# A change to a kernel

A Trainium2 kernel in raw Bass. Each change is traced through the code before it is run; then its result is given, and at the end why.

## The inputs

From the reference program:

~~~python
kernel_name = 'mk_gnn_preln_d2_gnn_r32_714f70'
~~~

The reference program's inputs, by name, type and shape:

~~~text
x: float32 [3125, 128]
src: int32 [53125]
dst: int32 [53125]
L0_gnn_W_in: float32 [128, 128]
L0_gnn_b_in: float32 [128]
L0_gnn_W1: float32 [128, 256]
L0_gnn_b1: float32 [256]
L0_gnn_W2: float32 [256, 128]
L0_gnn_b2: float32 [128]
L0_gnn_clearance: float32 [1]
L1_gnn_W1: float32 [128, 128]
L1_gnn_b1: float32 [128]
L1_gnn_W2: float32 [128, 128]
L1_gnn_b2: float32 [128]
~~~

## The kernel

This version passes the check below. Parts that the changes do not touch are left out, as marked.

~~~python
from contextlib import ExitStack
import concourse.bass as bass
from concourse import mybir
F32 = mybir.dt.float32
F16 = mybir.dt.float16
I32 = mybir.dt.int32
BF16 = mybir.dt.bfloat16
ALU = mybir.AluOpType
ACT = mybir.ActivationFunctionType
AX = mybir.AxisListType
NODES = 3125
P = 128
FULL = NODES // P
LAST = NODES - FULL * P
TILES = FULL + 1
SHORT = TILES - 1
STACK = 64
EDGES = 53125
FEAT = 128
HID = 256
STEPS = 12
DT = 0.5
EPS = 1e-5
GROUP_TILES = 4
GROUPS = [(0, 4), (4, 4), (8, 4), (12, 4), (16, 4), (21, 4), (20, 1)]
NG = len(GROUPS)
TAIL = NG - 1
SPANS = [(k0 * P, min(nt * P, NODES - k0 * P)) for k0, nt in GROUPS]
K_ORDER = [(k, g) for g, (k0, nt) in enumerate(GROUPS[:TAIL]) for k in range(k0, k0 + nt) if k != SHORT]
K_ORDER += [(SHORT, TAIL - 1), (GROUPS[TAIL][0], TAIL)]
K_FIRST = [e for e in K_ORDER if e[0] != SHORT] + [e for e in K_ORDER if e[0] == SHORT]
FIRST_BANK = [7, 6, 0, 1, 2, 6, 7]
HEAD = 2 * GROUP_TILES
LAST_HEAD = GROUP_TILES
WIN = 5
WINDOWS = NODES // WIN
WQ = 125
WCOLS = WINDOWS // WQ
WROW = TILES * WIN
SLOTS = 128
CHUNK = EDGES // WQ
BANK_WIN = 4
BANKS = 3
BATCH = BANKS * BANK_WIN
BATCHES = WINDOWS // BATCH
RUN = 2
EVERY = 4
TURN_AT = [2 + EVERY * g for g in range(NG)]
PROD_AT = [b + EVERY // 2 for b in TURN_AT]
LO_AT = [b + 4 for b in PROD_AT]
ENTRY_BATCHES = (LO_AT[-1] + 2) // 2 * 2
EARLY_FROM = LO_AT[0] + 2
EARLY_TILES = 2
EARLY_PARTS = [(0, FULL), (0, min(EARLY_TILES * (BATCHES - ENTRY_BATCHES), FULL))]
assert EARLY_FROM + FULL <= ENTRY_BATCHES
PACK = 4096
LANES = 32
BLOCK = NODES // 5
HALVES = [(0, 313), (313, BLOCK - 313)]
SUB = 5
TURNS = CHUNK // SUB
OPEN = 1
SCRATCH = TILES * FEAT + 512 + 128 + 1024 + 256 + 512
SPLIT_TOP = 14
LN_SCALE = 2.0**11
ROW_BOUND = 12.0
def gnn_kernel(nc, x, src, dst, W_in, b_in, W1, b1, W2, b2, clearance, G1, gb1, G2, gb2, out):
    ctx = ExitStack()
    with ctx:
        def sb(name, shape, dt):
            return ctx.enter_context(nc.sbuf_tensor(name, shape, dt))
        def sem(name):
            return ctx.enter_context(nc.semaphore(name))
        rdeg_dram = nc.dram_tensor("rdeg_scratch", (NODES,), F32).ap()
        dinv_dram = nc.dram_tensor("dinv_scratch", (NODES,), F32).ap()
        deg_dram = nc.dram_tensor("deg_scratch", (NODES,), F32).ap()
        packed_dram = nc.dram_tensor("packed_scratch", (EDGES,), I32).ap()
        x2_dram = nc.dram_tensor("x2_scratch", (NODES, FEAT), F32).ap()
        rest_dram = nc.dram_tensor("rest_scratch", (TILES, P, NODES), F16).ap()
        adj_flat = sb("adj", [P, TILES * NODES + 1], F16)
        adj = adj_flat[:, 0:TILES * NODES].rearrange("p (k d) -> p k d", k=TILES)
        state = sb("state", [P, TILES, FEAT], F32)
        hi = sb("hi", [P, TILES, FEAT], F16)
        lo = sb("lo", [P, TILES, FEAT], F16)
        w_in = sb("w_in", [FEAT, FEAT], F32)
        w1 = sb("w1", [FEAT, HID], F32)
# ... lines 87 to 94 left out
        scratch = sb("scratch", [128, SCRATCH], F32)
        at = [0]
        def col(n):
            at[0] += n
            return cols[:, at[0] - n:at[0]]
        decay = col(1)
        keep = col(1)
# ... lines 102 to 125 left out
        row = scratch[:, 0:NODES]
        xload = scratch[:, 0:TILES * FEAT].rearrange("p (k f) -> p k f", f=FEAT)
        o = TILES * FEAT
        agg = [scratch[:, o:o + 512], scratch[:, o + 512:o + 640]]
# ... lines 130 to 135 left out
        act_out = scratch[:, o:o + 512]
# ... lines 137 to 182 left out
        o = [0]
        def place(n, like=room):
            o[0] += n
            return like[:, o[0] - n:o[0]]
# ... lines 187 to 189 left out
        first = place(1)
# ... lines 191 to 211 left out
        ps = ctx.enter_context(nc.psum_tensor("ps", [128, 8, 512], F32))
# ... lines 213 to 264 left out
        s_lo = sem("lo_ready")
        s_agg = sem("sums_over_edges_ready")
        s_aggT = sem("means_ready")
        s_hid = sem("hidden_products_ready")
        s_gelu = sem("gelu_ready")
# ... lines 270 to 294 left out
        s_t = sem("norm_rows_ready")
        s_z = sem("second_layer_rows_ready")
        c_hi = [sem(f"gcn{n}_hi_ready") for n in range(2)]
        c_lo = [sem(f"gcn{n}_split_ready") for n in range(2)]
        c_agg = [sem(f"gcn{n}_sums_ready") for n in range(2)]
        c_aggT = [sem(f"gcn{n}_sums_scaled") for n in range(2)]
        c_out = [sem(f"gcn{n}_products_ready") for n in range(2)]
        c_use = [sem(f"gcn{n}_rows_ready") for n in range(2)]
        s_pad = sem("short_tile_cleared")
        s_pair = sem("short_tile_paired")
        g_pair = sem("general_rest_paired")
        g_chain = sem("general_norm_chain")
        g_norms = sem("general_norms_ready")
        g_normso = sem("general_norms_stored")
        g_dcol = sem("general_norm_columns_loaded")
        g_apair = sem("general_short_tile_paired")
        s_dcol = sem("degree_norm_columns_loaded")
        s_diag = sem("loops_added")
        s_sq = sem("weight_squares_summed")
        s_sqT = sem("weight_squares_totalled")
        s_top = sem("second_scale_ready")
        s_res = sem("result_stored")
        block = ctx.enter_context(nc.Block())
        def rows(t, dram, g):
            k0, nt = GROUPS[g]
            k1 = min(k0 + nt, FULL)
            pairs = [(t[:, k0:k1, :], dram[k0 * P:k1 * P, :].rearrange("(k p) f -> p k f", p=P))]
            if k0 + nt == TILES:
                pairs.append((t[0:LAST, SHORT, :], dram[FULL * P:NODES, :]))
            return pairs
        def parts(g):
            return 2 if sum(GROUPS[g]) == TILES else 1
        def tiles_of(t, g):
            k0, nt = GROUPS[g]
            return t[:, k0:k0 + nt, :].rearrange("p k f -> p (k f)")
        def window_layout(a):
            return a.rearrange("(g q d) -> q g d", g=WCOLS, q=WQ)
        @block.sync
        def _(sp):
# ... lines 334 to 340 left out
            sp.dma_start(e_in_d[112:WQ, 0:CHUNK], d_v[112:WQ, :]).then_inc(s_dst, 16)
            with nc.allow_non_contiguous_dma("the first edge of the next row of each"):
                sp.dma_start(e_in_d[0:WQ - 1, CHUNK:CHUNK + 1], d_next[:, 0:1]).then_inc(s_dst, 16)
            sp.dma_start(e_in_s[0:112, :], s_v_[0:112, :]).then_inc(s_src, 16)
# ... lines 345 to 352 left out
            def store_norms(done):
                sp.dma_start(window_layout(rdeg_dram), rdeg[0:WQ, :].rearrange("p (g d) -> p g d", g=WCOLS)
                             ).then_inc(done, 16)
                sp.dma_start(window_layout(dinv_dram), dinv[0:WQ, :].rearrange("p (g d) -> p g d", g=WCOLS)
                             ).then_inc(done, 16)
            def load_norm_columns(done):
                with nc.allow_non_contiguous_dma("a column of one float per node"):
                    sp.dma_start(dinv_col[:, 0:FULL], dinv_dram[0:FULL * P].rearrange("(k p) -> p k", p=P)
                                 ).then_inc(done, 16)
                    sp.dma_start(dinv_col[0:LAST, SHORT:TILES],
                                 dinv_dram[FULL * P:NODES].rearrange("(k p) -> p k", p=LAST)).then_inc(done, 16)
            sp.wait_ge(s_norms, 1)
            store_norms(s_norms_out)
# ... lines 366 to 370 left out
            with sp.If(missed != 0):
# ... lines 372 to 383 left out
                sp.wait_ge(g_degs, 16 * (5 + OPEN))
                sp.dma_start(rest_dram[SHORT, STACK:P, :], rest_dram[SHORT, 0:STACK, :]).then_inc(g_pair, 16)
                sp.dma_start(deg[0:WQ, :].rearrange("p (g d) -> p g d", g=WCOLS), window_layout(deg_dram)
                             ).then_inc(g_degl, 16)
                sp.wait_ge(g_pair, 16)
                sp.dma_start(adj[STACK:P, SHORT, :], adj[0:STACK, SHORT, :]).then_inc(g_apair, 16)
                sp.wait_ge(g_norms, 1)
                store_norms(g_normso)
# ... lines 392 to 396 left out
            for g in range(NG + 2):
                if g < NG:
                    sp.wait_ge(s_aggT, (STEPS - 1) * NG + g + 1 + OPEN)
                    for sbuf, dram in rows(xload, x, g):
                        sp.dma_start(sbuf, dram).then_inc(s_xr[g], 16)
# ... lines 402 to 419 left out
        def _(pool):
            big = dict(allow_small_or_imprecise_dtypes=True)
            nc.gpsimd.memset(e_in_d[:, CHUNK:CHUNK + 1], 1 << 20)
            nc.gpsimd.memset(state[:, SHORT, :], 0.0).then_inc(s_pad, 1)
            nc.gpsimd.iota(thresholds, pattern=[[WIN, WINDOWS]], base=0, channel_multiplier=0, **big)
            nc.gpsimd.iota(chunk_d[:, CHUNK + 1:CHUNK + 2], pattern=[[0, 1]], base=0, channel_multiplier=CHUNK, **big)
# ... lines 426 to 473 left out
                def stream_rest(turn, g):
                    c0, n = SPANS[g]
                    with pool.Fori(0, TILES) as k:
                        pool.wait_ge(s_restu, (turn * NG + g) * TILES + k + OPEN)
                        pool.dma_start(rest_tile[:, 0:n],
                                       rest_dram[bass.ds(k, 1), :, c0:c0 + n].rearrange("k p d -> p (k d)")
                                       ).then_inc(s_rest[g], 16)
# ... lines 481 to 484 left out
        def _(pe):
# ... lines 486 to 492 left out
            for g in range(WCOLS):
                pe.wait_ge(s_keys, g + 1)
                nc.tensor.transpose(ps[:, g, 0:WQ], wedge[:, g, :], ident[0:WQ, 0:WQ]).then_inc(s_keysT, 1)
            def degree_counts():
                pe.wait_ge(s_steps, 1)
                for g in range(WCOLS):
                    for d in range(WIN + 1):
                        mm = nc.tensor.matmul(ps[0:WQ, 7, g * (WIN + 1) + d:g * (WIN + 1) + d + 1],
                                              steps16[d][:, g * WQ:(g + 1) * WQ], ones16[:, 0:1], start=True, stop=True)
                mm.then_inc(s_counted, 1)
            def degree_total():
                pe.wait_ge(s_deg, 1)
                nc.tensor.matmul(ps[0:1, 7, 64:65], deg_sum[0:WQ, :], ones_col[0:WQ, :], start=True, stop=True
                                 ).then_inc(s_degsum, 1)
            def entry_transpose(g):
                k0, nt = GROUPS[g]
                pe.wait_ge(s_y, g + 1)
                if g >= 1:
                    pe.wait_ge(s_upd, g)
                for i in range(nt):
                    mm = nc.tensor.transpose(ps[:, 6, i * P:(i + 1) * P], state[:, k0 + i, :], ident[:, :])
                mm.then_inc(s_yT, 1)
            def entry_product(g, part):
                k0, nt = GROUPS[g]
                if part == 1:
                    for i in range(nt // 2, nt):
                        mm = nc.tensor.matmul(ps[:, 6, i * FEAT:(i + 1) * FEAT], yT[g % 2][:, i, :], w_in[:, :],
                                              start=False, stop=(i == nt - 1))
                    mm.then_inc(s_e, 1)
                    return
                pe.wait_ge(s_b_in, 64)
                pe.wait_ge(s_terms, 1)
                pe.wait_ge(s_yTc, g + 1)
                nc.tensor.matmul(ps[:, 6, 0:nt * FEAT], bias_ones,
                                 bias_terms.rearrange("p (o f) -> p o f", o=1).broadcast_to((terms, nt, FEAT)),
                                 start=True, stop=False)
                for i in range(nt // 2):
                    nc.tensor.matmul(ps[:, 6, i * FEAT:(i + 1) * FEAT], yT[g % 2][:, i, :], w_in[:, :],
                                     start=False, stop=False)
            def window(buf, w, bank, place):
                b, i_ = w // RUN, w % RUN
                target = bank[:, 0:BANK_WIN * WROW].rearrange("p (k c) -> p k c", k=TILES)
                return nc.tensor.matmul(target[:, :, place * WIN:(place + 1) * WIN], Lb[buf][:, b, :, i_],
                                        Rb[buf][:, b, :, i_].rearrange("p (k d) -> p k d", d=WIN),
                                        start=True, stop=True)
            def multiply(u, i):
                pe.wait_ge(s_lr[u], i + 1)
                pe.wait_ge(s_ev[u], i + OPEN)
                for w in range(BATCH):
                    mm = window(u, w, ps[:, 3 * u + w // BANK_WIN, :], w % BANK_WIN)
                mm.then_inc(s_mm[u], 1)
            def first_sums(g, part):
                c0, n = SPANS[g]
                for at in range(*part):
                    k = K_FIRST[at][0]
                    for values in (hi, lo):
                        if values is hi or k != SHORT:
                            mm = nc.tensor.matmul(ps[:, FIRST_BANK[g], 0:n], values[:, k, :], adj[:, k, c0:c0 + n],
                                                  start=(at == 0 and values is hi), stop=(k == SHORT))
                return mm
            for b in range(ENTRY_BATCHES):
                multiply(b % 2, b // 2)
                if b == 1:
                    degree_counts()
                if b == 4:
                    degree_total()
                if b in TURN_AT:
                    entry_transpose(TURN_AT.index(b))
                if b in PROD_AT:
                    entry_product(PROD_AT.index(b), 0)
                if b - 1 in PROD_AT:
                    entry_product(PROD_AT.index(b - 1), 1)
                if EARLY_FROM <= b < EARLY_FROM + FULL:
                    place = b - EARLY_FROM
                    if place == 0:
                        pe.wait_ge(s_flag, 1)
                    pe.wait_ge(s_lo, K_FIRST[place][1] + 1)
                    first_sums(0, (place, place + 1))
            pe.wait_ge(s_lo, NG)
            for b in range(ENTRY_BATCHES, BATCHES):
                multiply(b % 2, b // 2)
                for place in range((b - ENTRY_BATCHES) * EARLY_TILES, (b - ENTRY_BATCHES + 1) * EARLY_TILES):
                    if place < FULL:
                        first_sums(1, (place, place + 1))
            pe.wait_ge(s_last[0], 1)
            pe.wait_ge(s_ev[0], BATCHES // 2 + OPEN)
            window(0, 0, ps[:, 0, :], 0).then_inc(s_last[1], 1)
            missed = pe.value_load(flag[0:1, 0:1], min_val=0, max_val=1)
            with pe.If(missed != 0):
                pe.wait_ge(s_last[2], 1)
                for g in range(2):
                    if EARLY_PARTS[g][1]:
                        c0, n = SPANS[g]
                        nc.tensor.matmul(ps[:, FIRST_BANK[g], 0:n], hi[:, 0, :], adj[:, 0, c0:c0 + n],
                                         start=False, stop=True)
                pe.wait_ge(g_conv, 1)
                def tile_sum(j, number, left):
                    first = (j * (TILES + 1) + number) * TURNS
                    pe.wait_ge(g_ready, first + 1)
                    for b, (c0, n) in enumerate(HALVES):
                        nc.tensor.matmul(ps[:, b, 0:n], g_zero, c625[:, c0:c0 + n], start=True, stop=False)
                    with pe.Fori(0, TURNS) as c:
                        pe.wait_ge(g_ready, first + c + 1)
                        for s in range(SUB):
                            for b, (c0, n) in enumerate(HALVES):
                                mm = nc.tensor.matmul(ps[:, b, 0:n], left(s), gR[:, s, c0:c0 + n],
                                                      start=False, stop=False)
                        mm.then_inc(g_done, 1)
                    for b, (c0, n) in enumerate(HALVES):
                        mm = nc.tensor.matmul(ps[:, b, 0:n], g_zero, c625[:, c0:c0 + n], start=False, stop=True)
                    mm.then_inc(g_tile, 1)
                with pe.Fori(0, 5) as j:
                    with pe.Fori(0, TILES) as k:
                        pe.wait_ge(g_kept, j * TILES + k + OPEN)
                        pe.wait_ge(g_degk, j + OPEN)
                        tile_sum(j, k, lambda s: gL[:, s, :])
                    pe.wait_ge(g_kept, j * TILES + TILES + OPEN)
                    tile_sum(j, TILES, lambda s: g_one)
                pe.wait_ge(g_degk, 5 + OPEN)
                for g in range(2):
                    if EARLY_PARTS[g][1]:
                        first_sums(g, EARLY_PARTS[g])
                pe.wait_ge(g_apair, 16)
            def add_rest(turn, g, bank, r):
                n = SPANS[g][1]
                pe.wait_ge(s_rest[g], (turn * TILES + r + 1) * 16)
                nc.tensor.matmul(bank, hi[:, bass.ds(r, 1), :].rearrange("p k f -> p (k f)"), rest_tile[:, 0:n],
                                 start=False, stop=False)
                nc.tensor.matmul(bank, lo[:, bass.ds(r, 1), :].rearrange("p k f -> p (k f)"), rest_tile[:, 0:n],
                                 start=False, stop=False).then_inc(s_restu, 1)
            def edge_sums(turn, g, split, first, part=(0, TILES)):
                c0, n = SPANS[g]
                bank = ps_agg[2 if g == TAIL else g % 2][:, 0:n]
                his, los = split
                def product(values, k, is_first, is_last):
                    return nc.tensor.matmul(bank, values[:, k, :], adj[:, k, c0:c0 + n], start=is_first, stop=is_last)
                for at in range(*part):
                    k, owner = K_ORDER[at]
                    if g == 0 and owner == 0:
                        if at == 0:
                            pe.wait_ge(his, first + 1)
                            for i in range(GROUP_TILES):
                                product(hi, K_ORDER[i][0], i == 0, False)
                            pe.wait_ge(los, first + 1)
                            for i in range(GROUP_TILES):
                                mm = product(lo, K_ORDER[i][0], False, False)
                        continue
                    if g == 0:
                        pe.wait_ge(los, first + owner + 1)
                        if k == SHORT:
                            pe.wait_ge(s_pair, 16)
                    if k == K_ORDER[-1][0]:
                        with pe.If(missed != 0):
                            with pe.Fori(0, TILES) as r:
                                add_rest(turn, g, bank, r)
                    product(hi, k, at == 0, False)
                    if k != SHORT:
                        mm = product(lo, k, False, k == K_ORDER[-1][0])
                return mm
            pe.wait_ge(s_last[2], 1)
            pe.wait_ge(s_w, 16 * 8)
            def hidden(t, g):
                n = SPANS[g][1]
                pe.wait_ge(s_aggT, t * NG + g + 1 + OPEN)
                pe.wait_ge(s_gelu, t * 2 * NG + (2 * g if g < TAIL else 0) + OPEN)
                for h in range(2):
                    nc.tensor.matmul(ps_hid_tail[h] if g == TAIL else ps_hid[h][:, 0:n], w1[:, h * FEAT:(h + 1) * FEAT],
                                     agg[g == TAIL][:, 0:n], start=True, stop=True).then_inc(s_hid, 1)
            def outputs(t, g):
                nt = GROUPS[g][1]
                pe.wait_ge(s_gelu, t * 2 * NG + 2 * g + 2 + OPEN)
                pe.wait_ge(s_tanh, t * NG + (g if g < TAIL else 0) + OPEN)
                for i in range(nt):
                    for h in range(2):
                        mm = nc.tensor.matmul(ps_out[g == TAIL][:, i * FEAT:(i + 1) * FEAT],
                                              hid[g == TAIL][:, h, i * P:(i + 1) * P], w2[:, h, :],
                                              start=(h == 0), stop=(h == 1))
                mm.then_inc(s_out, 1)
            def step(t, last):
                for g in range(NG):
                    if g == 0:
                        edge_sums(t, 0, (s_hi, s_lo), t * NG, (HEAD, TILES)).then_inc(s_agg, 1)
                    else:
                        pe.wait_ge(s_aggT, t * NG + g - 1 + OPEN)
                        edge_sums(t, g, (s_hi, s_lo), t * NG).then_inc(s_agg, 1)
                    if g >= 2:
                        outputs(t, g - 2)
                    if g >= 1:
                        hidden(t, g - 1)
                hidden(t, TAIL)
                pe.wait_ge(s_aggT, t * NG + TAIL - 1 + OPEN)
                if last:
                    pe.wait_ge(s_diag, 1)
                    edge_sums(STEPS, 0, (c_hi[0], c_lo[0]), 0, (0, LAST_HEAD))
                else:
                    edge_sums(t + 1, 0, (s_hi, s_lo), (t + 1) * NG, (0, HEAD))
                outputs(t, TAIL - 1)
                outputs(t, TAIL)
            def first_step():
                def rest_and_short(g):
                    c0, n = SPANS[g]
                    bank = ps[:, FIRST_BANK[g], 0:n]
                    with pe.If(missed != 0):
                        with pe.Fori(0, TILES) as r:
                            add_rest(0, g, bank, r)
                    first_sums(g, (FULL, TILES)).then_inc(s_agg, 1)
                if EARLY_PARTS[1][1] < FULL:
                    first_sums(1, (EARLY_PARTS[1][1], FULL))
                first_sums(2, (0, FULL))
                pe.wait_ge(s_pair, 16)
                for g in range(3):
                    rest_and_short(g)
                for g in range(3, NG):
                    if g == 3:
                        first_sums(g, (0, HEAD))
                        hidden(0, 0)
                        first_sums(g, (HEAD, FULL))
                    else:
                        first_sums(g, (0, FULL))
                    rest_and_short(g)
                    outputs(0, g - 3)
                    hidden(0, g - 2)
                edge_sums(1, 0, (s_hi, s_lo), NG, (0, GROUP_TILES))
                outputs(0, TAIL - 2)
                hidden(0, TAIL - 1)
                hidden(0, TAIL)
                edge_sums(1, 0, (s_hi, s_lo), NG, (GROUP_TILES, HEAD))
                outputs(0, TAIL - 1)
                outputs(0, TAIL)
            first_step()
            with pe.Fori(1, STEPS - 1) as t:
                step(t, False)
            step(STEPS - 1, True)
            for layer in range(2):
                def product(g):
                    nt = GROUPS[g][1]
                    pe.wait_ge(c_aggT[layer], g + 1)
                    if 0 < g < TAIL:
                        pe.wait_ge(c_use[layer], g)
                    for i in range(nt):
                        mm = nc.tensor.matmul(ps_out[g == TAIL][:, i * FEAT:(i + 1) * FEAT],
                                              agg[g == TAIL][:, i * P:(i + 1) * P], wg[:, layer, :],
                                              start=True, stop=True)
                    mm.then_inc(c_out[layer], 1)
                if layer == 0:
                    pe.wait_ge(s_diag, 2)
                    for part in ((0, LAST_HEAD, 12), (1, 0, 12), (0, 12, 20), (1, 12, 20)):
                        edge_sums(STEPS, part[0], (c_hi[0], c_lo[0]), 0, part[1:])
                for g in range(NG):
# ... lines 742 to 745 left out
                    edge_sums(STEPS + layer, g, (c_hi[layer], c_lo[layer]), 0,
                              (20 if layer == 0 and g < 2 else 0, TILES)).then_inc(c_agg[layer], 1)
                    if g >= 1:
                        product(g - 1)
                    if layer == 0 and g == 3:
                        pe.wait_ge(s_sq, 1)
                        nc.tensor.matmul(ps[:, 7, 0:1], ones_all, top[:, 0:1], start=True, stop=True).then_inc(s_sqT, 1)
                product(TAIL)
        @block.scalar
        def _(act):
            def split_hi(group, state_count, factor):
                act.wait_ge(s_upd, state_count)
                nc.scalar.activation(tiles_of(hi, group), tiles_of(state, group), ACT.Copy, scale=factor
                                     ).then_inc(s_hi, 1)
            for done in (*s_ev, s_gelu, s_tanh):
# ... lines 761 to 777 left out
            def slot_edges(g):
                act.wait_ge(s_keysT, g + 1)
                nc.scalar.activation(edge_i[:, g * WQ:(g + 1) * WQ], ps[:, g, 0:WQ], ACT.Relu).then_inc(s_edge, 1)
            def slot_keys(g):
                act.wait_ge(s_bits, g + 1)
                q = slice(g * WQ, (g + 1) * WQ)
                nc.scalar.activation(key_l[:, q], row_i[:, q], ACT.Copy)
                nc.scalar.activation(key_r[:, q], lane_i[:, q], ACT.Copy).then_inc(s_kc, 1)
            act.wait_ge(s_ident, 2)
            nc.scalar.activation(root[:, 0:1], ones_col, ACT.Sqrt)
# ... lines 788 to 794 left out
            def entry_copy(g):
                nt = GROUPS[g][1]
                act.wait_ge(s_yT, g + 1)
                if g >= 2:
                    act.wait_ge(s_e, g - 1)
                nc.scalar.activation(yT[g % 2][:, 0:nt, :], ps[:, 6, 0:nt * P].rearrange("p (k f) -> p k f", f=P),
                                     ACT.Relu).then_inc(s_yTc, 1)
            def entry_tanh(g):
                act.wait_ge(s_e, g + 1)
                nc.scalar.activation(tiles_of(state, g), ps[:, 6, 0:GROUPS[g][1] * FEAT], ACT.Tanh).then_inc(s_upd, 1)
            def evict(u, i):
                act.wait_ge(s_mm[u], i + 1 + OPEN)
                nc.scalar.activation(
                    adj[:, :, bass.ds((i * 2 + u) * BATCH * WIN, BATCH * WIN)].rearrange(
                        "p k (b c) -> p b k c", b=BANKS),
                    ps[:, 3 * u:3 * u + 3, 0:BANK_WIN * WROW].rearrange(
                        "p b (k c) -> p b k c", k=TILES), ACT.Copy).then_inc(s_ev[u], 1)
            for b in range(ENTRY_BATCHES):
                evict(b % 2, b // 2)
                if b == 4:
                    act.wait_ge(s_deg1, 1)
                    nc.scalar.activation(root[0:WQ, :], root[0:WQ, :], ACT.Sqrt).then_inc(s_sqrt, 1)
                if b in TURN_AT:
                    entry_copy(TURN_AT.index(b))
                if b - 1 in PROD_AT:
                    entry_tanh(PROD_AT.index(b - 1))
                    split_hi(PROD_AT.index(b - 1), PROD_AT.index(b - 1) + 1, first_scale)
            with act.Fori(ENTRY_BATCHES // 2, BATCHES // 2) as i:
                for u in range(2):
                    evict(u, i)
            act.wait_ge(s_last[1], 1)
            nc.scalar.activation(
                adj[:, :, NODES - WIN:NODES],
                ps[:, 0, 0:BANK_WIN * WROW].rearrange("p (k c) -> p k c", k=TILES)[:, :, 0:WIN],
                ACT.Copy).then_inc(s_last[2], 1)
            act.wait_ge(s_last[2], 1)
            act.dma_start(adj[STACK:P, SHORT, :], adj[0:STACK, SHORT, :]).then_inc(s_pair, 16)
            def gelu(t, g):
                n = SPANS[g][1]
                act.wait_ge(s_out, t * NG + (g if g < TAIL else 0) + OPEN)
                for h in range(2):
                    act.wait_ge(s_hid, t * 2 * NG + 2 * g + (2 if g == TAIL else h + 1) + OPEN)
                    nc.scalar.activation(hid[g == TAIL][:, h, 0:n],
                                         ps_hid_tail[h] if g == TAIL else ps_hid[h][:, 0:n], ACT.Gelu,
                                         bias=b1c[:, h:h + 1], scale=now_unscale
                                         ).then_inc(s_gelu, 1)
            def tanh(t, g):
                n = GROUPS[g][1] * FEAT
                act.wait_ge(s_bias, t * NG + g + 1)
                act.wait_ge(s_upd, (t + 1) * NG + g)
                nc.scalar.activation(act_out[:, 0:n], ps_out[g == TAIL][:, 0:n], ACT.Tanh
                                     ).then_inc(s_tanh, 1)
            def next_hi(t, g):
                split_hi(g, (t + 1) * NG + g + 1, next_scale[:, :])
            def step(t, last):
                def norm_hi(g):
                    act.wait_ge(s_t, g + 1)
                    nc.scalar.activation(tiles_of(hi, g), tiles_of(state, g), ACT.Relu).then_inc(c_hi[0], 1)
                act.wait_ge(s_now, t + 1)
                for g in range(1, TAIL):
                    if g >= 2:
                        tanh(t, g - 2)
                    gelu(t, g - 1)
                act.wait_ge(s_agg, (t + 1) * NG)
                if last:
                    for g in range(3):
# ... lines 861 to 869 left out
                    norm_hi(6)
                else:
                    for g in range(4):
                        next_hi(t, g)
# ... lines 874 to 883 left out
            for g in range(3):
                tanh(0, g)
                gelu(0, g + 1)
            act.wait_ge(s_agg, NG)
            next_hi(0, 0)
            next_hi(0, 1)
# ... lines 890 to 911 left out
        def _(dve):
            chain = [0]
            def link(ins):
                chain[0] += 1
                ins.then_inc(s_v, 1)
                dve.wait_ge(s_v, chain[0])
            V = nc.vector
# ... lines 919 to 941 left out
            def power_of_two(dst_, inverse, src_):
                link(V.tensor_scalar(dst_.bitcast(I32), src_.bitcast(I32), 0x7F800000, None, ALU.bitwise_and))
                link(V.tensor_scalar(inverse.bitcast(I32), dst_.bitcast(I32), -1.0, float(254 << 23),
                                     ALU.mult, ALU.add))
# ... lines 946 to 958 left out
            def row_statistics(g):
                k0, nt = GROUPS[g]
                for k in range(k0, k0 + nt):
                    last_ = V.bn_stats(stats[:, k, :], state[:, k, :])
                return last_
            def variances():
                for k in range(TILES):
                    last_ = V.bn_aggr(mv[:, k, :], stats[:, k, :])
                link(last_)
                return V.tensor_scalar(ln_b[:, :], mv[:, :, 1], EPS, None, ALU.add)
            def key_group(g):
                dve.wait_ge(s_wedges[g], 16)
                V.tensor_scalar(wedge[:, g, :], wedge_i[:, g, :], wbase[:, g:g + 1], float(LANES * 1023), ALU.subtract,
                                ALU.min).then_inc(s_keys, 1)
            def key_fields(g):
                dve.wait_ge(s_edge, g + 1)
                q = slice(g * WQ, (g + 1) * WQ)
                V.tensor_scalar(row_i[:, q], edge_i[:, q], P - 1, None, ALU.bitwise_and)
                V.tensor_scalar(lane_i[:, q], edge_i[:, q], 7, None, ALU.arith_shift_right).then_inc(s_bits, 1)
# ... lines 978 to 986 left out
            def degree_steps():
                dve.wait_ge(s_kc, WCOLS)
                for d in range(WIN + 1):
                    last_ = V.tensor_scalar(steps16[d], key_r, float(LANES * d + 1), None, ALU.is_ge)
                last_.then_inc(s_steps, 1)
            def degrees():
                dve.wait_ge(s_counted, 1)
                sums = ps[0:WQ, 7, 0:WCOLS * (WIN + 1)].rearrange("p (g d) -> p g d", d=WIN + 1)
                link(V.tensor_copy(root[0:WQ, :].rearrange("p (g d) -> p g d", d=WIN), sums[:, :, 1:WIN + 1]))
                link(V.tensor_tensor(deg[0:WQ, :].rearrange("p (g d) -> p g d", d=WIN), sums[:, :, 0:WIN],
                                     root[0:WQ, :].rearrange("p (g d) -> p g d", d=WIN), ALU.subtract))
                V.tensor_reduce(deg_sum[0:WQ, :], deg[0:WQ, :], AX.X, ALU.add).then_inc(s_deg, 1)
                V.tensor_scalar(root[0:WQ, :], deg[0:WQ, :], 1.0, None, ALU.add).then_inc(s_deg1, 1)
                link(V.tensor_scalar(rdeg[0:WQ, :], deg[0:WQ, :], 1.0, None, ALU.max))
                link(V.reciprocal(rdeg[0:WQ, :], rdeg[0:WQ, :]))
            def norm_factors():
                dve.wait_ge(s_std, 1)
                link(V.reciprocal(ln_a[:, :], ln_a[:, :]))
                V.scalar_tensor_tensor(out=ln_b[:, :], in0=mv[:, :, 0], scalar=-1.0, in1=ln_a[:, :], op0=ALU.mult,
                                       op1=ALU.mult).then_inc(s_ln, 1)
            def lo_of(group, values, factor):
                k0, nt = GROUPS[group]
                k1 = min(k0 + nt, FULL)
                op = ALU.max if factor is None else ALU.mult
                if k1 < k0 + nt:
                    V.scalar_tensor_tensor(out=hi[STACK:P, SHORT, :], in0=values[0:STACK, SHORT, :],
                                           scalar=0.0 if factor is None else factor[0:STACK, :],
                                           in1=hi[0:STACK, SHORT, :], op0=op, op1=ALU.subtract)
                return V.scalar_tensor_tensor(out=lo[:, k0:k1, :], in0=values[:, k0:k1, :],
                                              scalar=0.0 if factor is None else factor,
                                              in1=hi[:, k0:k1, :], op0=op, op1=ALU.subtract)
            def split_lo(group, hi_count, factor):
                dve.wait_ge(s_hi, hi_count)
                lo_of(group, state, factor).then_inc(s_lo, 1)
            def bias_of(row_, nt):
                return bias[:, row_:row_ + 1, :].broadcast_to((P, nt, FEAT))
            def one_hots(u, first_window, nw):
                b, w = max(nw // RUN, 1), min(nw, RUN)
                for buf, keys, counts in ((Lb[u], key_l, count_l), (Rb[u], key_r, count_r)):
                    m = buf.shape[2]
                    k_ = keys[:, bass.ds(first_window, nw)].rearrange("p (b o w) -> p b o w", o=1, w=w)
                    c_ = counts[:, :, 0:w].rearrange("p (o i) w -> p o i w", o=1)
                    last_ = V.tensor_tensor(buf[:, 0:b, :, 0:w], c_.broadcast_to((128, b, m, w)),
                                            k_.broadcast_to((128, b, m, w)), ALU.is_equal)
                return last_
            def batch(u, i):
                dve.wait_ge(s_mm[u], i + OPEN)
                one_hots(u, (i * 2 + u) * BATCH, BATCH).then_inc(s_lr[u], 1)
            dve.wait_ge(s_counts, 1)
            for b in range(ENTRY_BATCHES):
                dve.wait_ge(s_kc, min(b * BATCH + BATCH - 1, WINDOWS - 1) // WQ + 1)
                batch(b % 2, b // 2)
                if b == 0:
# ... lines 1040 to 1052 left out
            with dve.Fori(ENTRY_BATCHES // 2, BATCHES // 2) as i:
                for u in range(2):
                    batch(u, i)
            dve.wait_ge(s_mm[0], BATCHES // 2 + OPEN)
            one_hots(0, WINDOWS - 1, 1).then_inc(s_last[0], 1)
            missed = dve.value_load(flag[0:1, 0:1], min_val=0, max_val=1)
            with dve.If(missed != 0):
# ... lines 1060 to 1069 left out
                def turns(j, number, with_left):
                    first_turn = (j * (TILES + 1) + number) * TURNS
                    with dve.Fori(0, TURNS) as c:
                        dve.wait_ge(g_conv, j * per_block + number + 2)
                        dve.wait_ge(g_done, first_turn + c + OPEN)
                        for s in range(SUB):
                            at_ = bass.ds(c * SUB + s, 1)
                            if with_left:
                                V.tensor_scalar(gL[:, s, :], c625[:, 0:128], e_sk[:, at_], None, ALU.is_equal)
                            last_ = V.tensor_scalar(gR[:, s, :], c625, e_dst[:, at_], None, ALU.is_equal)
                        last_.then_inc(g_ready, 1)
                    dve.wait_ge(g_tile, j * (TILES + 1) + number + 1)
                per_block = TILES + 2
                with dve.Fori(0, 5) as j:
                    V.tensor_copy(e_sk, e_src).then_inc(g_conv, 1)
                    with dve.Fori(0, TILES) as k:
                        turns(j, k, True)
                        dve.wait_ge(g_store, (j * TILES + k + OPEN) * 16)
                        for b, (c0, n_) in enumerate(HALVES):
                            last = V.tensor_copy(g_rest[:, c0:c0 + n_], ps[:, b, 0:n_])
                        last.then_inc(g_restk, 1)
                        dve.wait_ge(g_restk, j * TILES + k + 1)
                        for b, (c0, n_) in enumerate(HALVES):
                            last = V.tensor_tensor(
                                adj[:, bass.ds(k, 1), bass.ds(j * BLOCK + c0, n_)].rearrange("p k d -> p (k d)"),
                                ps[:, b, 0:n_], g_rest[:, c0:c0 + n_], ALU.subtract)
                        last.then_inc(g_kept, 1)
                        V.tensor_scalar(e_sk, e_sk, -float(P), None, ALU.add).then_inc(g_conv, 1)
                    turns(j, TILES, False)
                    dve.wait_ge(g_degs, (j + OPEN) * 16)
                    for b, (c0, n_) in enumerate(HALVES):
                        last = V.tensor_copy(g_deg[:, c0:c0 + n_], ps[0:1, b, 0:n_])
                    last.then_inc(g_degk, 1)
                    V.tensor_scalar(e_dst, e_dst, -float(BLOCK), None, ALU.add).then_inc(g_conv, 1)
                dve.wait_ge(g_degl, 16)
                number = [0]
                def then(ins):
                    number[0] += 1
                    ins.then_inc(g_chain, 1)
                    dve.wait_ge(g_chain, number[0])
                half_, y_ = root[0:WQ, :], dinv[0:WQ, :]
                then(V.tensor_scalar(rdeg[0:WQ, :], deg[0:WQ, :], 1.0, None, ALU.max))
                then(V.reciprocal(rdeg[0:WQ, :], rdeg[0:WQ, :]))
                then(V.tensor_scalar(deg[0:WQ, :], deg[0:WQ, :], 1.0, None, ALU.add))
                then(V.tensor_scalar(half_.bitcast(I32), deg[0:WQ, :].bitcast(I32), 1, None, ALU.arith_shift_right))
                then(V.tensor_scalar(y_.bitcast(I32), half_.bitcast(I32), -1.0, float(0x5F3759DF), ALU.mult, ALU.add))
                for _ in range(4):
                    then(V.tensor_tensor(half_, y_, y_, ALU.mult))
                    then(V.scalar_tensor_tensor(out=half_, in0=half_, scalar=-0.5, in1=deg[0:WQ, :], op0=ALU.mult,
                                                op1=ALU.mult))
                    then(V.scalar_tensor_tensor(out=y_, in0=half_, scalar=1.5, in1=y_, op0=ALU.add, op1=ALU.mult))
                V.memset(hid[0][0:1, 0:1, 0:1], 0.0).then_inc(g_norms, 1)
                dve.wait_ge(g_dcol, 32)
            dve.wait_ge(s_last[2], 1)
            V.memset(hid[0][:, :, SPANS[TAIL - 1][1]:512], 0.0)
            link(V.memset(agg[0][:, SPANS[TAIL - 1][1]:512], 0.0))
            dve.wait_ge(s_norms_in, 16)
            dve.wait_ge(s_dcol, 32)
            def means(t, g, first=False):
                c0, n_ = SPANS[g]
                dve.wait_ge(s_agg, t * NG + g + 1)
                dve.wait_ge(s_hid, t * 2 * NG + (2 * g if g < TAIL else 0) + OPEN)
                source = ps[:, FIRST_BANK[g], :] if first else ps_agg[2 if g == TAIL else g % 2]
                V.tensor_tensor(agg[g == TAIL][:, 0:n_], source[:, 0:n_],
                                row[:, c0:c0 + n_], ALU.mult).then_inc(s_aggT, 1)
            def add_bias(t, g):
                nt = GROUPS[g][1]
                dve.wait_ge(s_out, t * NG + g + 1 + OPEN)
                p_ = ps_out[g == TAIL][:, 0:nt * FEAT].rearrange("p (k f) -> p k f", f=FEAT)
                V.tensor_tensor(p_, p_, bias_of(1, nt), ALU.add).then_inc(s_bias, 1)
            def update(t, g):
                n_ = GROUPS[g][1] * FEAT
                dve.wait_ge(s_tanh, t * NG + g + 1 + OPEN)
                V.scalar_tensor_tensor(out=tiles_of(state, g), in0=tiles_of(state, g), scalar=now_keep,
                                       in1=act_out[:, 0:n_], op0=ALU.mult, op1=ALU.add).then_inc(s_upd, 1)
            def next_lo(t, g):
                split_lo(g, (t + 1) * NG + g + 1, next_scale[:, :])
            def step_scales(t):
                dve.wait_ge(s_hi, (t + 1) * NG)
                dve.wait_ge(s_lo, (t + 1) * NG)
                V.tensor_scalar(now_unscale, unscale[:, bass.ds(t, 1)], 1.0, None, ALU.mult)
                V.tensor_scalar(next_scale, scale[:, bass.ds(t + 1, 1)], 1.0, None, ALU.mult).then_inc(s_now, 1)
            def step(t, last):
                step_scales(t)
                if last:
                    last_step()
                    return
                for g in range(TAIL):
                    if g >= 2:
# ... lines 1159 to 1178 left out
            def add_loops(g):
                k0, nt = GROUPS[g]
                k1 = min(k0 + nt, FULL)
                diag = adj_flat[:, k0 * span:k1 * span].rearrange("p (k r) -> p k r", r=span)[:, :, 0:P]
                last_ = V.tensor_tensor(diag, diag, ident[:, :].rearrange("p (o d) -> p o d", o=1).broadcast_to((P, k1 - k0, P)),
                                        ALU.add)
                if k1 < k0 + nt:
                    for p0 in (0, STACK):
                        corner = adj_flat[p0:p0 + LAST, FULL * span:FULL * span + LAST]
                        last_ = V.tensor_tensor(corner, corner, ident[p0:p0 + LAST, p0:p0 + LAST], ALU.add)
                last_.then_inc(s_diag, 1)
# ... lines 1190 to 1221 left out
            def norm_rows(g):
                k0, nt = GROUPS[g]
                dve.wait_ge(s_fac, 1 if g < 3 else 2 if g < 5 else 3)
                dve.wait_ge(s_x2o[g], 16 * parts(g))
                for k in range(k0, k0 + nt):
                    last_ = V.tensor_scalar(state[:, k, :], state[:, k, :], ln_a[:, k:k + 1], ln_b[:, k:k + 1],
                                            ALU.mult, ALU.add)
                last_.then_inc(s_t, 1)
            def norm_lo(g):
                dve.wait_ge(s_t, g + 1)
                dve.wait_ge(c_hi[0], g + 1)
                lo_of(g, state, None).then_inc(c_lo[0], 1)
# ... lines 1234 to 1271 left out
            def first_step():
                step_scales(0)
                means(0, 0, True)
                means(0, 1, True)
                for g in range(3):
                    add_bias(0, g)
                    update(0, g)
                    means(0, g + 2, True)
                dve.wait_ge(s_now, 1)
                next_lo(0, 0)
                add_bias(0, 3)
                next_lo(0, 1)
                update(0, 3)
                means(0, 5, True)
                means(0, 6, True)
                add_bias(0, 4)
                next_lo(0, 2)
                update(0, 4)
                next_lo(0, 3)
                next_lo(0, 4)
                add_bias(0, 5)
                update(0, 5)
                add_bias(0, 6)
                update(0, 6)
                next_lo(0, 5)
                dve.wait_ge(s_hi, 2 * NG)
                V.tensor_copy(now_keep, keep)
                next_lo(0, 6)
# ... lines 1300 to 1303 left out
            for layer in range(2):
                def scaled(g):
                    c0, n_ = SPANS[g]
                    dve.wait_ge(c_agg[layer], g + 1)
                    if layer == 0:
                        dve.wait_ge(s_dinv[g], 16)
                    if 0 < g < TAIL:
                        dve.wait_ge(c_out[layer], g)
                    V.tensor_tensor(agg[g == TAIL][:, 0:n_], ps_agg[2 if g == TAIL else g % 2][:, 0:n_],
                                    row[:, c0:c0 + n_], ALU.mult).then_inc(c_aggT[layer], 1)
                def rows_out(g):
                    k0, nt = GROUPS[g]
# ... lines 1316 to 1335 left out
                def next_layer_lo(g):
                    dve.wait_ge(c_hi[1], g + 1)
                    lo_of(g, state, top[:, 2:3]).then_inc(c_lo[1], 1)
# ... lines 1339 to 1371 left out
_INS = ["x", "src", "dst", "L0_gnn_W_in", "L0_gnn_b_in", "L0_gnn_W1", "L0_gnn_b1", "L0_gnn_W2", "L0_gnn_b2",
        "L0_gnn_clearance", "L1_gnn_W1", "L1_gnn_b1", "L1_gnn_W2", "L1_gnn_b2"]
_OUTS = [((NODES, FEAT), "float32")]
def kernel(**inputs):
# ... lines 1376 to 1381 left out
    for name in _INS:
        a = _np.ascontiguousarray(inputs[name])
        arrays[f"in_{name}_dram"] = a
        args.append(nc.dram_tensor(f"in_{name}_dram", a.shape, _mybir.dt.from_np(a.dtype), kind="ExternalInput").ap())
    for i, (shape, dtype) in enumerate(_OUTS):
        dt = _mybir.dt.from_np(_np.dtype(dtype))
        args.append(nc.dram_tensor(f"out_{i}_dram", shape, dt, kind="ExternalOutput").ap())
# ... lines 1389 to 1393 left out
~~~

## The check

Each version is built for the chip and then run in the instruction-level simulator with its race detector on. The run must end, and the outputs must be finite and agree with the reference within bounds. A version can fail by a data race, a semaphore race, a deadlock, NaN or inf, wrong values, a read of memory that it has not written, or a refusal by the build. The simulator fills memory that was never written with NaN and refuses most reads of bytes that still belong to an earlier tile.

## Change 1, to the kernel above

~~~diff
--- before.py
+++ after.py
@@ -29,7 +29,8 @@
 K_ORDER = [(k, g) for g, (k0, nt) in enumerate(GROUPS[:TAIL]) for k in range(k0, k0 + nt) if k != SHORT]
 K_ORDER += [(SHORT, TAIL - 1), (GROUPS[TAIL][0], TAIL)]
 K_FIRST = [e for e in K_ORDER if e[0] != SHORT] + [e for e in K_ORDER if e[0] == SHORT]
-FIRST_BANK = [7, 6, 0, 1, 2, 6, 7]
+FIRST_BANK = [7, 6, 7, 0, 1, 6, 7]
+REST_BANK = [2] + FIRST_BANK[1:]
 HEAD = 2 * GROUP_TILES
 LAST_HEAD = GROUP_TILES
 WIN = 5
@@ -51,7 +52,9 @@
 ENTRY_BATCHES = (LO_AT[-1] + 2) // 2 * 2
 EARLY_FROM = LO_AT[0] + 2
 EARLY_TILES = 2
-EARLY_PARTS = [(0, FULL), (0, min(EARLY_TILES * (BATCHES - ENTRY_BATCHES), FULL))]
+EARLY_LATE = EARLY_TILES * (BATCHES - ENTRY_BATCHES)
+EARLY_PARTS = [(0, FULL), (0, FULL), (0, EARLY_LATE - FULL)]
+assert 0 < EARLY_LATE - FULL < FULL
 assert EARLY_FROM + FULL <= ENTRY_BATCHES
 PACK = 4096
 LANES = 32
@@ -310,6 +313,11 @@
         g_apair = sem("general_short_tile_paired")
         s_dcol = sem("degree_norm_columns_loaded")
         s_diag = sem("loops_added")
+        s_early = sem("first_group_summed")
+        s_kept = sem("first_group_kept")
+        s_both = sem("first_group_added")
+        g_first = sem("general_first_group_summed")
+        g_kept0 = sem("general_first_group_kept")
         s_sq = sem("weight_squares_summed")
         s_sqT = sem("weight_squares_totalled")
         s_top = sem("second_scale_ready")
@@ -548,7 +556,8 @@
                     for values in (hi, lo):
                         if values is hi or k != SHORT:
                             mm = nc.tensor.matmul(ps[:, FIRST_BANK[g], 0:n], values[:, k, :], adj[:, k, c0:c0 + n],
-                                                  start=(at == 0 and values is hi), stop=(k == SHORT))
+                                                  start=(at == 0 and values is hi),
+                                                  stop=(k == SHORT or (g == 0 and at == FULL - 1 and values is lo)))
                 return mm
             for b in range(ENTRY_BATCHES):
                 multiply(b % 2, b // 2)
@@ -567,20 +576,26 @@
                     if place == 0:
                         pe.wait_ge(s_flag, 1)
                     pe.wait_ge(s_lo, K_FIRST[place][1] + 1)
-                    first_sums(0, (place, place + 1))
+                    mm = first_sums(0, (place, place + 1))
+                    if place == FULL - 1:
+                        mm.then_inc(s_early, 1)
             pe.wait_ge(s_lo, NG)
             for b in range(ENTRY_BATCHES, BATCHES):
                 multiply(b % 2, b // 2)
                 for place in range((b - ENTRY_BATCHES) * EARLY_TILES, (b - ENTRY_BATCHES + 1) * EARLY_TILES):
                     if place < FULL:
                         first_sums(1, (place, place + 1))
+                    else:
+                        if place == FULL:
+                            pe.wait_ge(s_kept, 1)
+                        first_sums(2, (place - FULL, place - FULL + 1))
             pe.wait_ge(s_last[0], 1)
             pe.wait_ge(s_ev[0], BATCHES // 2 + OPEN)
             window(0, 0, ps[:, 0, :], 0).then_inc(s_last[1], 1)
             missed = pe.value_load(flag[0:1, 0:1], min_val=0, max_val=1)
             with pe.If(missed != 0):
                 pe.wait_ge(s_last[2], 1)
-                for g in range(2):
+                for g in (1, 2):
                     if EARLY_PARTS[g][1]:
                         c0, n = SPANS[g]
                         nc.tensor.matmul(ps[:, FIRST_BANK[g], 0:n], hi[:, 0, :], adj[:, 0, c0:c0 + n],
@@ -609,9 +624,10 @@
                     pe.wait_ge(g_kept, j * TILES + TILES + OPEN)
                     tile_sum(j, TILES, lambda s: g_one)
                 pe.wait_ge(g_degk, 5 + OPEN)
-                for g in range(2):
-                    if EARLY_PARTS[g][1]:
-                        first_sums(g, EARLY_PARTS[g])
+                first_sums(0, EARLY_PARTS[0]).then_inc(g_first, 1)
+                pe.wait_ge(g_kept0, 1)
+                for g in (1, 2):
+                    first_sums(g, EARLY_PARTS[g])
                 pe.wait_ge(g_apair, 16)
             def add_rest(turn, g, bank, r):
                 n = SPANS[g][1]
@@ -691,14 +707,17 @@
             def first_step():
                 def rest_and_short(g):
                     c0, n = SPANS[g]
-                    bank = ps[:, FIRST_BANK[g], 0:n]
+                    bank = ps[:, REST_BANK[g], 0:n]
+                    def short(p0, p1, first):
+                        return nc.tensor.matmul(bank, hi[p0:p1, SHORT, :], adj[p0:p1, SHORT, c0:c0 + n],
+                                                start=first, stop=(p1 == P))
+                    if g == 0:
+                        short(0, STACK, True)
                     with pe.If(missed != 0):
                         with pe.Fori(0, TILES) as r:
                             add_rest(0, g, bank, r)
-                    first_sums(g, (FULL, TILES)).then_inc(s_agg, 1)
-                if EARLY_PARTS[1][1] < FULL:
-                    first_sums(1, (EARLY_PARTS[1][1], FULL))
-                first_sums(2, (0, FULL))
+                    short(STACK if g == 0 else 0, P, False).then_inc(s_agg, 1)
+                first_sums(2, (EARLY_PARTS[2][1], FULL))
                 pe.wait_ge(s_pair, 16)
                 for g in range(3):
                     rest_and_short(g)
@@ -819,6 +838,8 @@
                 if b - 1 in PROD_AT:
                     entry_tanh(PROD_AT.index(b - 1))
                     split_hi(PROD_AT.index(b - 1), PROD_AT.index(b - 1) + 1, first_scale)
+            act.wait_ge(s_early, 1)
+            nc.scalar.activation(act_out, ps[:, FIRST_BANK[0], :], ACT.Copy).then_inc(s_kept, 1)
             with act.Fori(ENTRY_BATCHES // 2, BATCHES // 2) as i:
                 for u in range(2):
                     evict(u, i)
@@ -1120,6 +1141,10 @@
                     then(V.scalar_tensor_tensor(out=y_, in0=half_, scalar=1.5, in1=y_, op0=ALU.add, op1=ALU.mult))
                 V.memset(hid[0][0:1, 0:1, 0:1], 0.0).then_inc(g_norms, 1)
                 dve.wait_ge(g_dcol, 32)
+                dve.wait_ge(s_kept, 1)
+                dve.wait_ge(g_first, 1)
+                V.tensor_copy(act_out, ps[:, FIRST_BANK[0], :]).then_inc(g_kept0, 1)
+                dve.wait_ge(g_kept0, 1)
             dve.wait_ge(s_last[2], 1)
             V.memset(hid[0][:, :, SPANS[TAIL - 1][1]:512], 0.0)
             link(V.memset(agg[0][:, SPANS[TAIL - 1][1]:512], 0.0))
@@ -1129,6 +1154,12 @@
                 c0, n_ = SPANS[g]
                 dve.wait_ge(s_agg, t * NG + g + 1)
                 dve.wait_ge(s_hid, t * 2 * NG + (2 * g if g < TAIL else 0) + OPEN)
+                if first and g == 0:
+                    dve.wait_ge(s_kept, 1)
+                    V.tensor_tensor(act_out, act_out, ps[:, REST_BANK[0], :], ALU.add).then_inc(s_both, 1)
+                    dve.wait_ge(s_both, 1)
+                    V.tensor_tensor(agg[0], act_out, row[:, 0:n_], ALU.mult).then_inc(s_aggT, 1)
+                    return
                 source = ps[:, FIRST_BANK[g], :] if first else ps_agg[2 if g == TAIL else g % 2]
                 V.tensor_tensor(agg[g == TAIL][:, 0:n_], source[:, 0:n_],
                                 row[:, c0:c0 + n_], ALU.mult).then_inc(s_aggT, 1)
~~~

### Trace

1. The diff, hunk by hunk.
- `FIRST_BANK` becomes [7,6,7,0,1,6,7]; the new `REST_BANK` is [2,6,7,0,1,6,7].
- `EARLY_LATE`, a third entry of `EARLY_PARTS`, and an assert.
- Five semaphores: `s_early`, `s_kept`, `s_both`, `g_first`, `g_kept0`.
- `first_sums`: group 0 stops at place 23.
- PE entry loop: `s_early` is incremented. The later loop sums group 2 after `s_kept`.
- General branch on PE: groups 1 and 2 are closed. Group 0 is redone with `g_first`, then comes a wait on `g_kept0`.
- `rest_and_short`: group 0 goes to bank 2, with the short tile split at partition 64.
- ACT: copies bank 7 to `act_out`.
- DVE general branch: copies bank 7 to `act_out`.
- `means(0, 0, True)`: adds bank 2 to `act_out`, then multiplies into `agg[0]`.

2. Constants. FULL=24, LAST=53, TILES=25, BATCHES=52. `TURN_AT` ends at 26, `PROD_AT` at 28 and `LO_AT` at 32, so `ENTRY_BATCHES`=34 and `EARLY_FROM`=10. `EARLY_LATE`=2*18=36, so the third part is (0,12). The assert 0<12<24 holds, and 10+24<=34 holds.

3. Group 0 early sums. Place 0 runs at b=10, place 12 at b=22 and place 23 at b=33. `K_FIRST[23]` is (20, 6), which is not SHORT, so `lo` is multiplied, stop is True there, and `mm` carries `s_early`. The wait is `s_lo >= 7`. The hi of group 6 comes from ACT at b=29, before ACT waits on `s_early`. PE's b=33 needs the evictions of earlier batches, which ACT issues before that wait. No cycle shows in the printed lines.

4. Bank 7 handover. ACT reads `ps[:, FIRST_BANK[0], :]` after `s_early >= 1`. Matmuls complete in program order, so all 48 products have landed. PE meanwhile runs b=34 onward in banks 0 to 5, with group 1's sums in bank 6. At place 24, b=46, it waits `s_kept >= 1` before group 2's start=True clears bank 7. Group 1 takes places 0 to 23 at b=34 to 45, and group 2 takes 0 to 11 at b=46 to 51. `first_step` then adds 12 to 23 with `first_sums(2, (12, 24))`, and start is False because `at` is not 0. Every full tile is counted once.

5. Do the adj columns of group 2 exist at b=46? Its span is 1024 to 1535, and a batch is 60 columns, so batches 17 to 25 fill it. PE's `s_ev` wait in `multiply` at b=46 covers even batches through 44. Odd batches were covered through 43 by b=45. Group 1's columns 512 to 1023 end in batch 17, long evicted by b=34, when `s_ev[0]` covers batch 32 and `s_ev[1]` was last awaited for batch 31. Closed.

6. Short tile. Group 0 now does `short(0, 64, True)` in bank 2 and `short(64, 128, False)` after the If. Partitions 64 to 116 hold the rest of the split in `hi`, and the matching `adj` rows come from the DMA behind `s_pair`, which PE awaits. K=64 at starts 0 and 64 is legal. Other groups take `short(0, 128, False)`, the same product as before. Flags: the first half starts, `add_rest` accumulates, the second stops.

7. Do the two halves collide? They sit on different row tiles, rows 0-63 and 64-127, and write the same 512 columns of bank 2. With `missed` zero only a branch lies between them. The Trainium skill (PSUM) says two TensorE writes from different row tiles into one bank and quadrant can raise a collision on the chip, and that software must keep them apart. Matmuls do start and end in program order, which settles the accumulate order but not simultaneous access. This is a real hardware concern. The printed lines do not show whether the race detector models row tiles within one queue. It stays open.

8. Bank 2 before that write. The last window waits `s_ev[0] >= 26 + OPEN`, and PE waits `s_last[2]` before `first_step`. ACT is in order, so bank 2's evictions are over. Bank 0 held the last window and was read before `s_last[2]`; group 3 may take it. Bank 1, for group 4, is free likewise.

9. Bank reuse inside `first_step`. Group 5 reuses bank 6 after `hidden(0, 1)` waited on means 1. Group 6 reuses bank 7, now last used by group 2; `hidden(0, 2)` in the g=4 trip waits on means 2 first. `edge_sums(1, 0)` comes after `hidden(0, 4)`, so only banks 6 and 7 can still hold unread sums, as before the change. The live set during `hidden(0, 0)` changes from {6,0,1} to {6,7,0}. The old schedule writes group 6 into bank 7 with no GELU wait for `hidden(0, 3)`, so the full groups' hidden banks are not 7. The layout lines are left out.

10. DVE reads. `means(0, 0, True)` waits `s_agg >= 1`, which both halves of bank 2 precede, and `s_kept >= 1`, after ACT's write. It has one PSUM input and one SBUF input, both fp32, starting at partition 0. The in-place add has the same pattern on both sides. `s_both` orders the read after write before the multiply. `s_aggT` is incremented once and `return` skips the old path, so counts stay level. `agg[0]` and `row[:, 0:512]` are 512 wide.

11. `act_out` afterwards. ACT's `tanh(0, 0)` waits on `s_bias`, whose chain runs through `s_out`, `s_hid` and `s_aggT`, hence after the multiply has read it.

12. Does `act_out` share bytes with one-hot, key or general-path buffers alive at b=34? It lies past `row` in `scratch`. The placement lines are left out, so no overlap can be shown or excluded; nothing printed names a live buffer there.

13. General branch. PE closes groups 1 and 2, later redoes group 0 in bank 7, and increments `g_first`. DVE waits on it, copies, and increments `g_kept0`, which PE awaits before group 2 clears bank 7. DVE's earlier `g_dcol` wait hangs on SP, with no printed dependence on PE's group 1 and 2 sums. DVE's own wait on `g_kept0` orders its later add. Each new semaphore has one incrementer and a threshold of 1.

14. Weighing. No certain fault appears. The riskiest new access is the pair of half-height matmuls in bank 2, followed by the early write of `act_out` into shared scratch. For the first, `s_agg` on the second half and matmul order close the values but not the row-tile conflict. For bank 7, `pe.wait_ge(s_kept, 1)` closes the reuse. The forecast leans to a pass, with a PSUM conflict or an overlap race as the main alternative.

Verdict before the run: it passes the check (chance of passing: 60 in 100).

### Result

The version failed with a data race.

~~~text
PsumBankConflict: PSUM bank conflict (core 0): PE WRITE(ps) and the earlier PE WRITE(ps) both use PSUM bank 2, partitions 0-31, and nothing orders them: the earlier instruction is PE instruction #868 and engine PE is only synchronized with PE instructions through #843. PSUM collision: two Tensor Engine matmuls from different row tiles (stationary operands at SBUF partitions 0 and 64, tiling mode 64x128) write the same PSUM bank quadrant (partitions 0-127 and 0-127) without ordering. The PE array runs different row tiles of one tiling mode concurrently; on trn2 this is NRT error 1004 (PSUM_COLLISION) at 4 or more fp32 columns per matmul and silently wrong sums at 1-2 columns.
Prior Instruction I-1784 :  PE Matmult wait:S[short_tile_paired]>=16 out=[dt.float32@ps_set+1024:[[4096, 128], [1, 512]]] in=[dt.float16@adj_set+75000:[[78126, 64], [1, 512]], dt.float16@hi_set+3072:[[3200, 64], [1, 128]]] start_tensor_calc=True stop_tensor_calc=False tile_size=(64, 128) tile_position=(0, 0) 
Current Instruction I-1810 :  PE Matmult out=[dt.float32@ps_set+1024:[[4096, 128], [1, 512]]] in=[dt.float16@adj_set+5075064:[[78126, 64], [1, 512]], dt.float16@hi_set+207872:[[3200, 64], [1, 128]]] start_tensor_calc=False stop_tensor_calc=True tile_size=(64, 128) tile_position=(64, 0)  update:S[sums_over_edges_ready]++1
~~~

## Trying a fix

Step 7 found this: I-1784, `short(0, STACK, True)` at row tile (0, 0), and I-1810, `short(STACK, P, False)` at (64, 0), both write bank 2 unordered. The second half must wait for the first's completion increment; `s_early` can carry it as count 2.

~~~diff
--- before.py
+++ after.py
@@ -713,5 +713,6 @@
                                                 start=first, stop=(p1 == P))
                     if g == 0:
-                        short(0, STACK, True)
+                        short(0, STACK, True).then_inc(s_early, 1)
+                        pe.wait_ge(s_early, 2)
                     with pe.If(missed != 0):
                         with pe.Fori(0, TILES) as r:
~~~

PE issues the second half only after the first has completed, and no new semaphore is allocated. The second increment of `s_early` cannot race with ACT's wait for 1: PE has already passed `pe.wait_ge(s_kept, 1)`, which ACT raises after that wait. Count 2 is reached by exactly two increments, so no deadlock arises. A hidden fault in the later use of `act_out` or of the moved banks is the remaining risk, and weighs little. Chance of passing: 88 in 100.

The patched version passed the check.

The run confirms that counting to 2 on `s_early` orders the two bank 2 writes. The patched version was not run on a chip. This cures the fault; it gives up the overlap of the two halves, and when `missed` is not zero the `add_rest` products also wait for the first half. "Must wait" is too strong, since one full-height product would also avoid the pair. The other groups already issue one, and no other half-height pair is printed. The general branch's new hunks were not tested alone.

## Why change 1 failed

The deciding rule is on the Trainium skill's PSUM page: different row tiles may not write one bank and quadrant at the same time, and software must synchronize them. Matmuls that start and end in order do not give that.

Before the change, `first_sums(g, (FULL, TILES))` made the short tile one full-height product, so no second row tile existed. A chip would be harmed: the page measured error 1004 at 4 or more fp32 columns for such pairs. This kernel was not run on a chip.

The trace in hindsight. Step 7 reached the exact pair and the exact rule, then ended with "It stays open" because "The printed lines do not show whether the race detector models row tiles within one queue." It treated a hazard stated for the chip as one that might escape the check. Nothing printed closed the suspicion: when `missed` is zero, no completion wait stands between the two products. It should have been the finding.

Step 6 called the K=64 products legal, which is true of each alone but says nothing of the pair. Step 14 then wrote "No certain fault appears" although step 7 held one.

The `act_out` overlap that step 12 left open raised no error in the run of the patched version. The counts in steps 2 to 5 (24 places, b=10 to 33, 36 late places, batches 17 to 25) recount correctly.

To carry over. When two matmuls run on different row tiles, as when a change splits a contraction into partition ranges, check whether they write the same PSUM bank and quadrant. If they do, and both run in one tiling mode, TensorE queue order does not keep them apart: put a real completion wait or an explicit drain between them, give them separate banks, or make them one full-height product.
